# A change to a kernel

A Trainium2 kernel in raw Bass. Each change is traced through the code before it is run; then its result is given, and at the end why.

## The inputs

From the reference program:

~~~python
kernel_name = 'mk_vit_tower_cls_d2_tok_img768_r4_c0331a'
~~~

The reference program's inputs, by name, type and shape:

~~~text
x: float32 [4, 3, 64, 64]
cls_tok: float32 [1, 1, 192]
L0_tok_W0: float32 [64, 48]
L0_tok_b0: float32 [64]
L0_tok_W1: float32 [64, 192]
L0_tok_b1: float32 [64]
L0_tok_W2: float32 [64, 768]
L0_tok_b2: float32 [64]
L0_tok_Wf: float32 [192, 192]
L0_tok_bf: float32 [192]
L0_tok_idx0: int32 [4096]
L0_tok_idx1: int32 [1024]
L0_tok_idx2: int32 [256]
L0_attn_sc_token: float32 [1, 196, 192]
L0_attn_W_qkv: float32 [192, 576]
L0_attn_W_proj: float32 [192, 192]
L0_attn_b_proj: float32 [192]
L0_ffn_phi: float32 [192, 32, 32]
L0_ffn_scale: float32 [1]
L0_ffn_w1: float32 [32, 192, 768]
L0_ffn_b1: float32 [32, 768]
L0_ffn_w2: float32 [32, 768, 192]
L0_ffn_b2: float32 [32, 192]
L1_attn_w_in: float32 [576, 192]
L1_attn_b_in: float32 [576]
L1_attn_w_sf: float32 [576, 3]
L1_attn_b_sf: float32 [576]
L1_attn_h: float32 [48, 512]
L1_attn_norm_w: float32 [192]
L1_attn_w_out: float32 [192, 192]
L1_attn_b_out: float32 [192]
L1_ffn_router_w: float32 [192, 8]
L1_ffn_wi: float32 [8, 192, 768]
L1_ffn_wo: float32 [8, 768, 192]
~~~

## The kernel

This version passes the check below. Parts that the changes do not touch are left out, as marked.

~~~python
from contextlib import ExitStack
import concourse.bass as bass
from concourse import mybir
STAGES = 5
P = 128
B = 4
D = 192
DC = 2
DK = D // DC
NP_ = 256
JT = NP_ // P
TAIL = B * JT
NT = TAIL + 1
L = NP_ + 1
QUAD = 32
# ... lines 16 to 21 left out
AXX = mybir.AxisListType.X
ds = bass.ds
def bc(ap, axis, n):
    v = ap.unsqueeze(axis)
    return v.broadcast_to([*v.shape[:axis], n, *v.shape[axis + 1:]])
# ... lines 27 to 30 left out
        self.ps = ctx.enter_context(nc.psum_tensor("banks", [P, 8, 512], F32))
        self.ident = self.sb("ident", [P, P])
        self.h = self.sb("h", [P, NT, D])
        self.xn = self.sb("xn", [P, NT, D])
        self.xt = self.sb("xt", [DK, DC, NT * P])
# ... lines 36 to 40 left out
        self.ones = self.sb("ones", [P, P])
        self.s_half, self.s_ones = self.sem("half_ready"), self.sem("ones_ready")
        self.preload = []
        self.s_ident = self.sem("ident_loaded")
    def sb(self, name, shape, dt=F32, ctx=None):
        return (ctx or self.ctx).enter_context(self.nc.sbuf_tensor(name, shape, dt))
    def sem(self, name):
        s = self.nc.alloc_semaphore(name=name)
        if self.in_stage:
            self.stage_sems.append(s)
        return s
class Norm:
# ... lines 53 to 59 left out
        self.turned = k.sem(f"{tag}_norm_turned")
        self.xt_ready = k.sem(f"{tag}_norm_xt_ready")
# ... lines 62 to 78 left out
    def tensor(self, pe, src_ready=None):
        k = self.k
        src_ready = src_ready or self.normed
        for t in range(NT):
            pe.wait_ge(src_ready, t + 1)
            for c in range(DC):
                at = (t % 2) * 2 * P + c * P
# ... lines 86 to 88 left out
    def scalar(self, act):
        k = self.k
        for g in range((NT + 1) // 2):
            n = min(2, NT - 2 * g)
            act.wait_ge(self.turned, 2 * g + n)
            act.activation(
                k.xt[:, :, 2 * g * P:(2 * g + n) * P].rearrange("p c (t q) -> p t c q", t=n),
                k.ps[0:DK, g, 0:2 * n * P].rearrange("p (t c q) -> p t c q", t=n, c=DC),
                ACT.Copy).then_inc(self.xt_ready, 1)
NORM_BANKS = (NT + 1) // 2
# ... lines 99 to 102 left out
def stage_tok(k, a):
    nc, ps = k.nc, k.ps
    with ExitStack() as st:
        def sb(name, shape, dt=F32):
            return k.sb(name, shape, dt, st)
# ... lines 108 to 133 left out
        cls_in = k.sem("tok_cls_loaded")
# ... lines 135 to 144 left out
        with nc.Block() as block:
            @block.sync
            def _(sp):
# ... lines 148 to 150 left out
                sp.dma_start(k.ident[:, :], a["ident"]).then_inc(k.s_ident, 16)
# ... lines 152 to 161 left out
                for b in range(B):
                    sp.dma_start(k.h[QUAD * b:QUAD * b + 1, TAIL, :], a["cls"]).then_inc(cls_in, 16)
                for dst, src, loaded in k.preload:
                    sp.dma_start(dst, src).then_inc(loaded, 16)
                sp.wait_ge(cls_in, 16 * B)
            @block.gpsimd
            def _(pool):
                pool.memset(k.h[:, TAIL, :], 0.0).then_inc(cls_zero, 1)
                pool.memset(k.half[:, :], -0.5).then_inc(k.s_half, 1)
                pool.memset(k.ones[:, :], 1.0).then_inc(k.s_ones, 1)
# ... lines 172 to 185 left out
            def _(pe):
# ... lines 187 to 206 left out
                for b in range(B):
                    mm = pe.transpose(ps[0:96, 5, b * P:(b + 1) * P],
                                      g1b[:, b, :], k.ident[:, :])
# ... lines 210 to 220 left out
                for i in range(2):
                    pe.wait_ge(by0, i + 1)
                    for b in range(B):
                        mm = pe.transpose(ps[0:48, i, b * P:(b + 1) * P],
                                          g0b[:, i, b, :], k.ident[:, :])
# ... lines 226 to 232 left out
                for t in range(TAIL):
                    b, j = t // JT, t % JT
# ... lines 235 to 241 left out
            def _(act):
                for i in range(2):
                    act.wait_ge(tr2, i + 1)
                    act.activation(x2t[:, i, :, :].rearrange("p b q -> p (b q)"), ps[0:48, i, :],
                                   ACT.Copy).then_inc(xt2, 1)
                act.wait_ge(zm2, 1)
                for i in range(2):
                    act.activation(z2[:, 2 * i:2 * i + 2, :].rearrange("p b d -> p (b d)"),
                                   ps[0:16, 3 + i, 0:2 * D], ACT.Copy).then_inc(zr2, 1)
                act.wait_ge(zm1, 1)
                for i in range(2):
                    act.activation(z1[0:64, 2 * i:2 * i + 2, :].rearrange("p b d -> p (b d)"),
                                   ps[0:64, 6 + i, 0:2 * D], ACT.Copy).then_inc(zr1, 1)
                act.wait_ge(ym0, 2)
                act.activation(y0t[:, 512:1024], ps[0:E_TOK, 5, :], ACT.Identity,
                               bias=tb[:, 0:1]).then_inc(yr0[1], 1)
            @block.vector
            def _(dve):
                dve.wait_ge(ym2, 1)
                dve.tensor_scalar(y2t[:, :], ps[0:E_TOK, 2, 0:64], tb[:, 2:3], None,
                                  ALU.add).then_inc(yr2, 1)
# ... lines 263 to 269 left out
                dve.tensor_scalar(y1t[:, :], ps[0:E_TOK, 2, 256:512], tb[:, 1:2], None,
                                  ALU.add).then_inc(yr1, 1)
                for i in range(2):
                    dve.wait_ge(got0[i], 256)
                    dve.tensor_copy(g0b[:, i, :, :].rearrange("p b (g c) -> p b g c", c=3),
                                    g0[:, i, :, :].rearrange("p g (b c) -> p b g c", b=B)
                                    ).then_inc(by0, 1)
                for i in range(2):
                    dve.wait_ge(tr0, i + 1)
                    dve.tensor_copy(
                        x0t[:, :].rearrange("p (b j q) -> p b j q", b=B, j=2)[:, :, i, :],
                        ps[0:48, i, :].rearrange("p (b q) -> p b q", b=B)).then_inc(xt0, 1)
                dve.wait_ge(ym0, 1)
                dve.tensor_scalar(y0t[:, 0:512], ps[0:E_TOK, 2, :], tb[:, 0:1], None,
                                  ALU.add).then_inc(yr0[0], 1)
                for b in range(B):
                    dve.wait_ge(hm, JT * (b + 1))
                    dve.tensor_copy(k.h[:, JT * b:JT * b + JT, :].rearrange("p t d -> p (t d)"),
                                    ps[:, (3, 4, 6, 7)[b], 0:JT * D]).then_inc(hr, 1)
def store(k, out):
    stored = k.sem("out_stored")
    with k.nc.Block() as block:
        @block.sync
        def _(sp):
            for b in range(B):
                sp.dma_start(out[b, 1:L, :].rearrange("(j p) d -> p j d", p=P),
                             k.h[:, JT * b:JT * (b + 1), :]).then_inc(stored, 16)
                sp.dma_start(out[b, 0:1, :], k.h[QUAD * b:QUAD * b + 1, TAIL, :]).then_inc(stored, 16)
            sp.wait_ge(stored, 16 * 2 * B)
# ... lines 299 to 536 stand in the diff
    def rows(w):
        return w.reshape(DC, DK, -1).transpose(1, 0, 2)
    def quarters(w):
        o = np.zeros((D, HEADS, QUAD), w.dtype)
# ... lines 541 to 555 stand in the diff
ES = EX * SL
HID = 768
HJ = HID // P
R = P // SL
EC = EX // R
L2_TINY = 1e-24
def alloc_soft(k, a, st):
    k.w1 = [k.sb(f"soft_w1_{r}", [DK, DC, HID], F32, st) for r in range(R)]
    k.w2 = [k.sb(f"soft_w2_{r}", [P, HJ, D], F32, st) for r in range(R)]
    k.b1 = k.sb("soft_b1", [P, EX, HJ], F32, st)
    k.b2 = k.sb("soft_b2", [EX, D], F32, st)
    k.scale = k.sb("soft_scale", [DK, 1], F32, st)
    k.s_w = [k.sem(f"soft_w_loaded{r}") for r in range(R)]
    k.s_soft = k.sem("soft_small_loaded")
    k.preload += [(k.b1[:, :, :], a["sb1"], k.s_soft), (k.b2[:, :], a["sb2"], k.s_soft),
                  (k.scale[:, :], a["sscale"].broadcast_to([DK, 1]), k.s_soft)]
    for r in range(R):
        k.preload += [(k.w1[r][:, :, :], a["sw1"][r], k.s_w[r]), (k.w2[r][:, :, :], a["sw2"][r], k.s_w[r])]
def stage_soft(k, a):
    nc, ps = k.nc, k.ps
    with ExitStack() as st:
        slots = k.sb("slots", [DK, DC, EX, B * SL], F32, st)
        cwt = k.sb("combine_t", [P, EC, NT * P], F32, st)
        cst = k.sb("expert_share_t", [EX, NT * P], F32, st)
        soft_dispatch(k, a, slots, cwt, cst)
        soft_experts(k, a, slots, cwt, cst)
def soft_dispatch(k, a, slots, cwt, cst):
    nc, ps = k.nc, k.ps
    ORDER = [TAIL, *range(TAIL)]
    with ExitStack() as st:
        def sb(name, shape, dt=F32):
            return k.sb(name, shape, dt, st)
# ... lines 588 to 609 left out
        norm = Norm(k, "soft")
# ... lines 611 to 615 left out
        logit, me_r, ngm_r, sub, exped, f0_r = (
            k.sem(f"soft_{n}") for n in ("logits", "expert_max", "max", "shifted", "exp", "max_factor"))
        se_r, fs_r, zi_r, f_r, cs_r, dw_r, cw_r, g_r = (
            k.sem(f"soft_{n}") for n in ("sums", "weighted_sums", "zinv", "f", "share", "dw", "cw", "g"))
# ... lines 620 to 622 left out
        with nc.Block() as block:
# ... lines 624 to 627 left out
            def _(pool):
                pool.memset(half[:, :], -0.5).then_inc(half_r, 1)
                norm.gpsimd(pool)
# ... lines 631 to 635 left out
                for n, t in enumerate(ORDER):
# ... lines 637 to 641 left out
                    pool.tensor_tensor(cw[:, n % 2, :].rearrange("p (e s) -> p e s", e=EX),
                                       ex[:, n % 2, :].rearrange("p (e s) -> p e s", e=EX),
                                       bc(f[:, t, :], 2, SL), ALU.mult).then_inc(cw_r, 1)
            @block.tensor
            def _(pe):
                pe.wait_ge(sq_r, 2)
                for c in range(2):
                    for d in range(DC):
                        mm = pe.matmul(ps[0:DK, 5 + c, :], k.ones[0:DK, 0:DK],
# ... lines 651 to 654 left out
                pe.wait_ge(norm.xt_ready, NORM_BANKS)
# ... lines 656 to 664 left out
                def turn(n):
                    pe.wait_ge(cw_r, n + 1)
                    if n >= 1:
                        pe.wait_ge(cwt_r, 2 * n)
                    for e in range(EC):
                        mm = pe.transpose(ps[:, 4 + e // 4, (e % 4) * P:(e % 4 + 1) * P],
                                          cw[:, n % 2, e * P:(e + 1) * P], k.ident[:, :])
                    mm.then_inc(cw_t, 1)
                def slot_inputs(b):
                    pe.wait_ge(dw_r, 2 * b + 3)
                    for q in range(4):
# ... lines 676 to 684 left out
                        row = slice(QUAD * b, QUAD * b + 1)
# ... lines 686 to 701 left out
            def _(act):
# ... lines 703 to 705 left out
                for t in range(NT):
                    act.wait_ge(norm.normed, t + 1)
                    act.activation(dw[:, 0, 0:D], k.xn[:, t, :], ACT.Square,
                                   accum_out=ss[:, t:t + 1]).then_inc(ss_r, 1)
                    act.wait_ge(ss_r, t + 1)
                norm.scalar(act)
                for n in range(NT):
                    t = ORDER[n]
                    act.wait_ge(sub, n + 1)
                    act.activation(ex[:, n % 2, :], ex[:, n % 2, :], ACT.Exp).then_inc(exped, 1)
                    act.wait_ge(ngm_r, n + 1)
                    act.activation(f0[:, t, :], me[:, t, :], ACT.Exp,
                                   bias=ngm[:, t:t + 1]).then_inc(f0_r, 1)
                    act.wait_ge(cw_t, n + 1)
                    for c in range(2):
                        act.activation(cwt[:, 4 * c:4 * c + 4, t * P:(t + 1) * P],
                                       ps[:, 4 + c, :].rearrange("p (e q) -> p e q", e=4),
                                       ACT.Copy).then_inc(cwt_r, 1)
# ... lines 724 to 737 left out
            def _(dve):
# ... lines 739 to 754 left out
                def shift(n):
# ... lines 756 to 766 left out
                    dve.tensor_reduce(ngm[:, t:t + 1], me[:, t, :], AXX, ALU.max,
                                      negate=True).then_inc(ngm_r, 1)
# ... lines 769 to 794 left out
def soft_experts(k, a, slots, cwt, cst):
    nc, ps = k.nc, k.ps
    with ExitStack() as st:
# ... lines 798 to 803 left out
        with nc.Block() as block:
# ... lines 805 to 812 left out
            def _(pe):
# ... lines 814 to 847 left out
                for b in range(B):
                    at = TAIL * P + QUAD * b
# ... lines 850 to 854 left out
            def _(act):
                with act.Fori(0, EC) as i:
                    for r in range(R):
                        for j in range(HJ):
                            if j % 3 == 0:
                                act.wait_ge(l1, (i * R + r) * 2 + j // 3 + 1)
                            ins = act.activation(
                                hid[:, r % 2, j, :],
                                ps[:, 2 * (r % 2) + j // 3, (j % 3) * P:(j % 3 + 1) * P], ACT.Gelu,
                                bias=k.b1[:, ds(i * R + r, 1), j])
# ... lines 865 to 867 left out
            def _(dve):
# ... lines 869 to 876 left out
                for g in range(TAIL // 2):
                    dve.wait_ge(comb, 2 * g + 2)
                    hh = k.h[:, 2 * g:2 * g + 2, :].rearrange("p t d -> p (t d)")
                    dve.tensor_tensor(hh, hh, ps[:, g, 0:2 * D], ALU.add).then_inc(added, 1)
                for b in range(B):
                    dve.wait_ge(comb_c, b + 1)
                    hh = k.h[QUAD * b:QUAD * b + 1, TAIL, :]
# ... lines 884 to 909 left out
def hyena_inputs(k, a, xs):
    nc, ps = k.nc, k.ps
    with ExitStack() as st:
        def sb(name, shape, dt=F32):
            return k.sb(name, shape, dt, st)
# ... lines 915 to 923 left out
        norm = Norm(k, "hy")
# ... lines 925 to 928 left out
        with nc.Block() as block:
# ... lines 930 to 943 left out
            def _(pe):
                norm.tensor(pe)
                pe.wait_ge(w_in, 80)
                for b in range(B):
                    if b == 3:
                        pe.wait_ge(norm.xt_ready, NORM_BANKS)
                    for j in range(JT):
                        for d in range(DC):
                            at = (j * DC + d) * P
# ... lines 953 to 971 left out
                def turn(q):
                    pe.wait_ge(c2, q + 1)
                    if q >= 1:
                        pe.wait_ge(xr, 3 * q)
                    main, cls = (1, 0) if q < 2 else (0, NP_)
                    for j in range(JT):
                        for b in range(B):
                            mm = pe.transpose(ps[:, 6 + j, b * DK:(b + 1) * DK],
                                              uc[:, q % 2, b, main + j * P:main + (j + 1) * P],
                                              k.ident[0:DK, 0:DK])
                    for b in range(B):
                        mm = pe.matmul(ps[0:1, 3 * (q % 2) + 2, P + b * DK:P + (b + 1) * DK],
                                       uc[:, q % 2, b, cls:cls + 1], k.ident[0:DK, 0:DK], start=True, stop=True)
                    mm.then_inc(tm, 1)
# ... lines 986 to 992 left out
            def _(act):
# ... lines 994 to 1001 left out
                def bias(q):
                    u, main, cls = (uf, 3, 2) if q < 2 else (ub, 0, NP_)
# ... lines 1004 to 1030 left out
            def _(dve):
# ... lines 1032 to 1034 left out
                for q in range(UC):
# ... lines 1036 to 1039 left out
                    u, at = (uf, (0, 1, 2)) if q < 2 else (ub, (2, 1, 0))
# ... lines 1041 to 1048 left out
def hyena_mix(k, a, xs):
    nc, ps = k.nc, k.ps
    (x0, x0c), (x1, x1c), (xv, xvc) = xs
    GN = HG * B
    with ExitStack() as st:
        def sb(name, shape, dt=F32):
            return k.sb(name, shape, dt, st)
# ... lines 1056 to 1073 left out
        ms_r, mse_r, rms_r, yn_r, yn_t, yt_r, proj, h1, h2 = (
# ... lines 1075 to 1077 left out
        with nc.Block() as block:
# ... lines 1079 to 1114 left out
            def _(pe):
# ... lines 1116 to 1138 left out
                for t in range(NT):
                    pe.wait_ge(yn_r, t + 1)
                    for d in range(DC):
                        at = (t % 2) * 2 * P + d * P
# ... lines 1143 to 1238 left out
    nc, ps = k.nc, k.ps
    with ExitStack() as st:
        def sb(name, shape, dt=F32):
            return k.sb(name, shape, dt, st)
        rw = sb("router_w", [DK, DC, SE])
        tri = sb("before", [P, P])
# ... lines 1245 to 1250 left out
        zeros = sb("zeros", [P, D])
# ... lines 1252 to 1276 left out
        norm = Norm(k, "switch")
        c_in, zero, cleared = (k.sem(f"switch_{n}") for n in ("consts_loaded", "zeros_ready", "scratch_clear"))
# ... lines 1279 to 1591 left out
~~~

## The check

Each version is built for the chip and then run in the instruction-level simulator with its race detector on. The run must end, and the outputs must be finite and agree with the reference within bounds. A version can fail by a data race, a semaphore race, a deadlock, NaN or inf, wrong values, a read of memory that it has not written, or a refusal by the build. The simulator fills memory that was never written with NaN and refuses most reads of bytes that still belong to an earlier tile.

## Change 1, to the kernel above

~~~diff
--- before.py
+++ after.py
@@ -299,238 +299,380 @@
 HEADS = 12
 DH = D // HEADS
 HC = 3
+HG4 = 4
 SC = 196
 NK = L + SC
-KT = 4
-KR = -(-NK // KT)
-NKP = KT * KR
-STEPS = HEADS * JT + 1
+VW = QUAD
+K_TILES = ((0, P), (P, P), (2 * P, 99), (2 * P + 98, 99))
+V_ROWS = (P, P, 98, 99)
+CHUNKS = B * HC
+N_ATTN_W = 8 + B
 def alloc_attn(k, a, st):
     k.wq = k.sb("wq", [DK, DC, HC * P], F32, st)
     k.wk = k.sb("wk", [DK, DC, HC * P], F32, st)
     k.wv = k.sb("wv", [DK, DC, D], F32, st)
-    k.wp = k.sb("wp", [DK, DC, D], F32, st)
-    k.bp = k.sb("bp", [1, D], F32, st)
-    k.head_of_row = k.sb("head_of_row", [P, HC, HEADS], F32, st)
-    k.head_dims = k.sb("head_dims", [HEADS, D], F32, st)
-    k.xb = k.sb("xb", [DK, DC, NKP], F32, st)
+    k.wp = k.sb("wp", [P, HC, D], F32, st)
+    k.head_mask = k.sb("head_mask", [P, HC, QUAD], F32, st)
+    k.sum_of_row = k.sb("sum_of_row", [P, P], F32, st)
+    k.one_row = k.sb("one_row", [P, 1], F32, st)
+    k.sct = k.sb("sct", [DK, DC, SC], F32, st)
+    k.x2 = k.sb("x2", [DK, DC, B, 98], F32, st)
     k.s_attn_w = k.sem("attn_weights_loaded")
     k.preload += [(dst, a[n], k.s_attn_w) for dst, n in (
         (k.wq[:, :, :], "wq"), (k.wk[:, :, :], "wk"), (k.wv[:, :, :], "wv"), (k.wp[:, :, :], "wp"),
-        (k.bp[:, :], "bp"), (k.head_of_row[:, :, :], "head_of_row"),
-        (k.head_dims[:, :], "head_dims"), (k.xb[:, :, L:NKP], "sct"))]
+        (k.head_mask[:, :, :], "head_mask"), (k.sum_of_row[:, :], "sum_of_row"),
+        (k.one_row[:, :], "one_row"), (k.sct[:, :, :], "sct"))]
+    for b in range(B):
+        k.preload += [(k.x2[:, :, b, 1:98], a["sct"][:, :, 0:97], k.s_attn_w)]
 def stage_attn(k, a):
     nc, ps = k.nc, k.ps
     with ExitStack() as st:
         def sb(name, shape, dt=F32):
             return k.sb(name, shape, dt, st)
-        qt = sb("qt", [P, HC, L])
-        kt = sb("kt", [P, HC, NKP])
-        vt = sb("vt", [KR, KT, D])
-        qc = sb("qc", [P, HC, HEADS])
-        prob = sb("prob", [P, 3, NKP])
-        pt = sb("pt", [KR, 3, KT * P])
-        nmax = sb("nmax", [P, STEPS])
-        rsum = sb("rsum", [P, STEPS])
-        rinv = sb("rinv", [P, STEPS])
-        on = sb("on", [P, JT, D])
-        oc = sb("oc", [HEADS, D])
-        ot = sb("ot", [DK, JT, DC, P])
-        otc = sb("otc", [DK, DC, P])
+        xq = sb("xq", [DK, DC, B, L])
+        qt = sb("qt", [P, HC, B, L])
+        kt = sb("kt", [P, HC, B, NK])
+        vt = sb("vt", [P, 3 * B + 1, HEADS * VW])
+        qc = sb("qc", [P, HC, B, QUAD])
+        nmc = sb("nmc", [P, 1])
+        pcr = sb("pcr", [P, NK])
+        pct = sb("pct", [P, 4, P])
+        nm = sb("nm", [P, 2, JT, P])
+        qa = sb("qa", [P, 2, NP_])
+        pt = sb("pt", [P, 4, 2, 2, L])
+        oc = sb("oc", [P, 2, L])
+        rinv = sb("rinv", [P, 2, JT, HG4])
+        rwide = sb("rwide", [P, 2, JT, P])
+        ot = sb("ot", [P, 2, HC, NP_])
+        clso = sb("clso", [P, B, HC])
+        rcls = sb("rcls", [P, CHUNKS])
+        otc = sb("otc", [P, HC, P])
         norm = Norm(k, "attn")
-        xb_r = k.sem("attn_xb_ready")
-        zero = k.sem("attn_pads_zero")
-        q_m, k_m, v_m = (k.sem(f"attn_{n}_product") for n in "qkv")
-        q_r, k_r, v_r = (k.sem(f"attn_{n}_ready") for n in "qkv")
-        qc_r = k.sem("attn_cls_q_ready")
-        score, negmax, exped = (k.sem(f"attn_{n}") for n in ("scores", "negmax", "exp"))
-        turned, pt_r, pv = (k.sem(f"attn_{n}") for n in ("probs_turned", "pt_ready", "pv"))
-        rinv_r, on_r, on_t, ot_r = (k.sem(f"attn_{n}") for n in ("rinv", "out_scaled", "out_turned", "ot"))
-        otc_m, otc_r, proj, h_r = (k.sem(f"attn_{n}") for n in ("cls_turned", "cls_ot", "proj", "h_added"))
-        proj_c = k.sem("attn_cls_proj")
-        LAG = 2
+        zero, ones_r = k.sem("attn_pads_zero"), k.sem("attn_v_ones")
+        xq_r, x2_r = k.sem("attn_xq_ready"), k.sem("attn_x2_ready")
+        ksc_m, v3_m, ksc_r, v3_r = (k.sem(f"attn_{n}") for n in ("ksc", "v3", "ksc_ready", "v3_ready"))
+        q_m, k_m, v_m, v2_m = (k.sem(f"attn_{n}_product") for n in ("q", "k", "v", "v2"))
+        q_r, k_r, v_r, v2_r = (k.sem(f"attn_{n}_ready") for n in ("q", "k", "v", "v2"))
+        qc_r, sc_m, nmc_r, pcr_r, pct_m, pct_r = (
+            k.sem(f"attn_cls_{n}") for n in ("q", "scores", "negmax", "exp", "turned", "pt"))
+        score, maxed, mrow, qa_r = (k.sem(f"attn_{n}") for n in ("scores", "negmax", "max_rows", "q_less_max"))
+        scored_t, exped, cls_in, pv = (k.sem(f"attn_{n}") for n in ("scores_t", "exp", "cls_columns", "pv"))
+        oc_r, clso_r, sums_t, rinv_r, rwide_r, rinv_b, ot_r = (
+            k.sem(f"attn_{n}") for n in ("out_copied", "cls_out", "sums_turned", "rinv", "rinv_wide",
+                                         "rinv_spread", "ot"))
+        proj, h_r = k.sem("attn_proj"), k.sem("attn_h_added")
+        csum, rcls_r, otc_r, proj_c = (k.sem(f"attn_cls_{n}") for n in ("sums", "rinv", "ot", "proj"))
         with nc.Block() as block:
             @block.gpsimd
             def _(pool):
-                pool.memset(prob[:, :, NK:NKP], 0.0).then_inc(zero, 1)
+                pool.memset(vt[:, :, :], 0.0).then_inc(zero, 1)
+                pool.memset(nm[:, :, :, :], 0.0).then_inc(zero, 1)
                 pool.memset(otc[:, :, :], 0.0).then_inc(zero, 1)
+                pool.wait_ge(zero, 3)
+                pool.memset(vt[:, :, DH:HEADS * VW:VW], 1.0).then_inc(ones_r, 1)
                 norm.gpsimd(pool)
+                def widen(n):
+                    pool.wait_ge(rinv_r, n + 1)
+                    pool.tensor_copy(rwide[:, n % 2, :, :].rearrange("p j (g q) -> p j g q", g=HG4),
+                                     bc(rinv[:, n % 2, :, :], 3, QUAD)).then_inc(rwide_r, 1)
+                for n in range(CHUNKS):
+                    b, c = n // HC, n % HC
+                    for i in range(4):
+                        g, t = i // 2 * 2, i % 2 * 2
+                        s, kr = 4 * n + i, P if i % 2 == 0 else 99
+                        if s == 0:
+                            pool.wait_ge(pct_r, 2)
+                        if s >= 4:
+                            pool.wait_ge(pv, s - 3)
+                        at = QUAD * b + 4 * c + g
+                        pool.tensor_copy(pt[0:kr, s % 4, :, :, NP_],
+                                         pct[0:kr, t:t + 2, at:at + 2].rearrange("p t g -> p g t")
+                                         ).then_inc(cls_in, 1)
+                        if i == 0 and n >= 1:
+                            widen(n - 1)
+                    pool.wait_ge(oc_r, n + 1)
+                    pool.tensor_copy(clso[:, b, c:c + 1], oc[:, n % 2, NP_:L]).then_inc(clso_r, 1)
+                widen(CHUNKS - 1)
             @block.tensor
             def _(pe):
+                pe.wait_ge(k.s_attn_w, 16 * N_ATTN_W)
+                for c in range(HC):
+                    for d in range(DC):
+                        mm = pe.matmul(ps[:, 5 + c, 0:SC], k.wk[:, d, c * P:(c + 1) * P], k.sct[:, d, :],
+                                       start=d == 0, stop=d == DC - 1)
+                    mm.then_inc(ksc_m, 1)
+                for d in range(DC):
+                    mm = pe.matmul(ps[0:99, 5, 256:256 + D], k.sct[:, d, 97:SC], k.wv[:, d, :],
+                                   start=d == 0, stop=d == DC - 1)
+                mm.then_inc(v3_m, 1)
                 norm.tensor(pe)
-                pe.wait_ge(k.s_attn_w, 16 * 8)
-                pe.wait_ge(k.s_ones, 1)
-                pe.wait_ge(zero, 2)
-                pe.wait_ge(norm.xt_ready, NORM_BANKS)
-                with pe.Fori(0, B) as i:
-                    pe.wait_ge(xb_r, i * 2 + 2)
+                for b in range(B):
+                    if b == 0:
+                        pe.wait_ge(xq_r, NORM_BANKS)
+                        pe.wait_ge(x2_r, 1)
+                        pe.wait_ge(ksc_r, HC)
+                        pe.wait_ge(v3_r, 1)
                     for c in range(HC):
+                        if b > 0:
+                            pe.wait_ge(q_r, (b - 1) * HC + c + 1)
                         for d in range(DC):
-                            mm = pe.matmul(ps[:, c, 0:L], k.wq[:, d, c * P:(c + 1) * P],
-                                           k.xb[:, d, 0:L], start=d == 0, stop=d == DC - 1)
+                            mm = pe.matmul(ps[:, c, 0:L], k.wq[:, d, c * P:(c + 1) * P], xq[:, d, b, :],
+                                           start=d == 0, stop=d == DC - 1)
                         mm.then_inc(q_m, 1)
                     for c in range(HC):
+                        if b > 0:
+                            pe.wait_ge(k_r, (b - 1) * HC + c + 1)
                         for d in range(DC):
-                            mm = pe.matmul(ps[:, 3 + c, 0:NKP], k.wk[:, d, c * P:(c + 1) * P],
-                                           k.xb[:, d, :], start=d == 0, stop=d == DC - 1)
+                            mm = pe.matmul(ps[:, 3 + c, 0:L], k.wk[:, d, c * P:(c + 1) * P], xq[:, d, b, :],
+                                           start=d == 0, stop=d == DC - 1)
                         mm.then_inc(k_m, 1)
-                    for t in range(KT):
+                    if b > 0:
+                        pe.wait_ge(v_r, b)
+                    for t in range(JT):
                         for d in range(DC):
-                            mm = pe.matmul(ps[0:KR, 6 + t // 2, (t % 2) * D:(t % 2 + 1) * D],
-                                           k.xb[:, d, t * KR:(t + 1) * KR], k.wv[:, d, :],
-                                           start=d == 0, stop=d == DC - 1)
-                        mm.then_inc(v_m, 1)
-                    def scores(s):
-                        h, j = s // JT, s % JT
-                        c, g = h // 4, h % 4
-                        if s < 3:
-                            pe.wait_ge(q_r, i * HC + HC)
-                            pe.wait_ge(k_r, i * HC + HC)
-                        else:
-                            pe.wait_ge(exped, i * STEPS + s - 2)
-                        if s < STEPS - 1:
-                            row = slice(QUAD * g, QUAD * g + DH)
-                            pe.matmul(ps[:, s % 3, 0:NK], qt[row, c, j * P:(j + 1) * P],
-                                      kt[row, c, 0:NK], start=True, stop=True).then_inc(score, 1)
-                        else:
-                            pe.wait_ge(qc_r, i + 1)
-                            for c in range(HC):
-                                mm = pe.matmul(ps[0:HEADS, s % 3, 0:NK], qc[:, c, :], kt[:, c, 0:NK],
-                                               start=c == 0, stop=c == HC - 1)
-                            mm.then_inc(score, 1)
-                    def turn(s):
-                        pe.wait_ge(exped, i * STEPS + s + 1)
-                        if s >= 3:
-                            pe.wait_ge(pt_r, i * STEPS + s - 2)
-                        for t in range(KT):
-                            mm = pe.transpose(ps[0:KR, 3 + s % 3, t * P:(t + 1) * P],
-                                              prob[:, s % 3, t * KR:(t + 1) * KR], k.ident[:, :])
-                        mm.then_inc(turned, 1)
-                    def values(s):
-                        pe.wait_ge(pt_r, i * STEPS + s + 1)
-                        if s == 0:
-                            pe.wait_ge(v_r, i * 2 + 2)
-                        h, j = s // JT, s % JT
-                        for t in range(KT):
-                            if s < STEPS - 1:
-                                mm = pe.matmul(ps[:, 6 + j, h * DH:(h + 1) * DH],
-                                               pt[:, s % 3, t * P:(t + 1) * P],
-                                               vt[:, t, h * DH:(h + 1) * DH],
-                                               start=t == 0, stop=t == KT - 1)
-                            else:
-                                mm = pe.matmul(ps[0:HEADS, 6, 256:256 + D],
-                                               pt[:, s % 3, t * P:t * P + HEADS], vt[:, t, :],
-                                               start=t == 0, stop=t == KT - 1)
-                        mm.then_inc(pv, 1)
-                    for s in range(STEPS + LAG + 1):
-                        if s < STEPS:
-                            scores(s)
-                        if 0 <= s - LAG < STEPS:
-                            turn(s - LAG)
-                        if s - LAG - 1 >= 0:
-                            values(s - LAG - 1)
-                    pe.wait_ge(on_r, i * 3 + 3)
+                            mm = pe.matmul(ps[:, 6, t * D:(t + 1) * D], xq[:, d, b, t * P:(t + 1) * P],
+                                           k.wv[:, d, :], start=d == 0, stop=d == DC - 1)
+                    mm.then_inc(v_m, 1)
+                    if b > 0:
+                        pe.wait_ge(v2_r, b)
                     for d in range(DC):
-                        mm = pe.matmul(ps[0:DK, 4, d:d + 1], oc[:, d * DK:(d + 1) * DK],
-                                       k.ones[0:HEADS, 0:1], start=True, stop=True)
-                    mm.then_inc(otc_m, 1)
+                        mm = pe.matmul(ps[0:98, 7, 0:D], k.x2[:, d, b, :], k.wv[:, d, :],
+                                       start=d == 0, stop=d == DC - 1)
+                    mm.then_inc(v2_m, 1)
+                pe.wait_ge(q_r, HC * B)
+                pe.wait_ge(k_r, HC * B)
+                pe.wait_ge(v_r, B)
+                pe.wait_ge(v2_r, B)
+                pe.wait_ge(zero, 3)
+                pe.wait_ge(ones_r, 1)
+                def scores(n, i):
+                    b, c, j = n // HC, n % HC, i // 2
+                    if 4 * n + i >= 1:
+                        pe.wait_ge(maxed, 4 * n + i)
+                    for q in range(2):
+                        g = i % 2 * 2 + q
+                        row = slice(QUAD * g, QUAD * g + DH)
+                        mm = pe.matmul(ps[:, q, 0:NK], qt[row, c, b, j * P:(j + 1) * P], kt[row, c, b, :],
+                                       start=True, stop=True)
+                    mm.then_inc(score, 1)
+                def max_rows(n):
+                    pe.wait_ge(maxed, 4 * n + 4)
+                    if n >= 2:
+                        pe.wait_ge(ot_r, n - 1)
+                    if n >= 4 and n % HC == 1:
+                        pe.wait_ge(h_r, n // HC)
                     for j in range(JT):
-                        for d in range(DC):
-                            at = (j * DC + d) * P
-                            mm = pe.transpose(ps[0:DK, 3, at:at + P], on[:, j, d * DK:(d + 1) * DK],
-                                              k.ident[:, :])
-                    mm.then_inc(on_t, 1)
-                    pe.wait_ge(ot_r, i + 1)
+                        mm = pe.matmul(ps[:, 7, j * P:(j + 1) * P], nm[:, n % 2, j, :], k.ident[:, :],
+                                       start=True, stop=True)
+                    mm.then_inc(mrow, 1)
+                def scores_t(n, i):
+                    b, c, s = n // HC, n % HC, 4 * n + i
+                    if i == 0:
+                        pe.wait_ge(qa_r, n + 1)
+                    if s >= 2:
+                        pe.wait_ge(exped, s - 1)
+                    for u in range(2):
+                        at, kr = K_TILES[i % 2 * 2 + u]
+                        for q in range(2):
+                            g = i // 2 * 2 + q
+                            row = slice(QUAD * g, QUAD * g + DH + 1)
+                            mm = pe.matmul(ps[0:kr, 2 + s % 2 * 2 + q, u * NP_:(u + 1) * NP_],
+                                           kt[row, c, b, at:at + kr], qa[row, n % 2, :], start=True, stop=True)
+                    mm.then_inc(scored_t, 1)
+                def values(n, i):
+                    b, c, s = n // HC, n % HC, 4 * n + i
+                    pe.wait_ge(exped, s + 1)
+                    pe.wait_ge(cls_in, s + 1)
+                    if i == 0 and n >= 1:
+                        pe.wait_ge(oc_r, n)
+                    for u in range(2):
+                        t = i % 2 * 2 + u
+                        tile, vr = 3 * b + t if t < 3 else 3 * B, V_ROWS[t]
+                        for q in range(2):
+                            g = i // 2 * 2 + q
+                            at = (4 * c + g) * VW
+                            mm = pe.matmul(ps[QUAD * g:QUAD * (g + 1), 6, 0:L], vt[0:vr, tile, at:at + VW],
+                                           pt[0:vr, s % 4, q, u, :], start=t == 0, stop=t == 3)
+                    mm.then_inc(pv, 1)
+                def turn_sums(n):
+                    pe.wait_ge(oc_r, n + 1)
+                    pe.wait_ge(qa_r, min(n + 2, CHUNKS))
+                    if n % HC == 0 and n >= HC:
+                        pe.wait_ge(h_r, n // HC)
                     for j in range(JT):
-                        out = ps[:, 5, j * D:(j + 1) * D]
-                        for d in range(DC):
-                            pe.matmul(out, ot[:, j, d, :], k.wp[:, d, :], start=d == 0, stop=False)
-                        mm = pe.matmul(out, k.ones[0:1, :], k.bp[:, :], start=False, stop=True)
+                        mm = pe.transpose(ps[:, 7, j * P:(j + 1) * P], oc[:, n % 2, j * P:(j + 1) * P],
+                                          k.ident[:, :])
+                    mm.then_inc(sums_t, 1)
+                def spread(n):
+                    pe.wait_ge(rwide_r, n + 1)
+                    for j in range(JT):
+                        mm = pe.matmul(ps[:, 7, NP_ + j * P:NP_ + (j + 1) * P], rwide[:, n % 2, j, :],
+                                       k.ident[:, :], start=True, stop=True)
+                    mm.then_inc(rinv_b, 1)
+                def project(b):
+                    pe.wait_ge(ot_r, HC * (b + 1))
+                    for j in range(JT):
+                        for c in range(HC):
+                            mm = pe.matmul(ps[:, 7, j * D:(j + 1) * D], ot[:, b % 2, c, j * P:(j + 1) * P],
+                                           k.wp[:, c, :], start=c == 0, stop=c == HC - 1)
                     mm.then_inc(proj, 1)
-                pe.wait_ge(otc_r, B)
-                out = ps[:, 4, 0:D]
-                for d in range(DC):
-                    pe.matmul(out, otc[:, d, :], k.wp[:, d, :], start=d == 0, stop=False)
-                pe.matmul(out, k.ones[0:1, :], k.bp[:, :], start=False, stop=True).then_inc(proj_c, 1)
+                pe.wait_ge(qc_r, 1)
+                for c in range(HC):
+                    for b in range(B):
+                        mm = pe.matmul(ps[QUAD * b:QUAD * (b + 1), 6, 0:NK], qc[:, c, b, :], kt[:, c, b, :],
+                                       start=c == 0, stop=c == HC - 1)
+                mm.then_inc(sc_m, 1)
+                for i in range(4):
+                    scores(0, i)
+                pe.wait_ge(pcr_r, 1)
+                for t in range(4):
+                    at, kr = K_TILES[t]
+                    mm = pe.transpose(ps[0:kr, 7, t * P:(t + 1) * P], pcr[:, at:at + kr], k.ident[:, :])
+                mm.then_inc(pct_m, 1)
+                pe.wait_ge(pct_r, 2)
+                max_rows(0)
+                for n in range(CHUNKS + 1):
+                    for i in range(4):
+                        if n + 1 < CHUNKS:
+                            scores(n + 1, i)
+                        if n < CHUNKS:
+                            scores_t(n, i)
+                        if i == 0 and n >= 1:
+                            turn_sums(n - 1)
+                        if i >= 1 and n < CHUNKS:
+                            values(n, i - 1)
+                        if i == 2 and n >= 1:
+                            spread(n - 1)
+                        if i == 3 and n >= 1 and n % HC == 0:
+                            project(n // HC - 1)
+                    if n + 1 < CHUNKS:
+                        max_rows(n + 1)
+                    if n < CHUNKS:
+                        values(n, 3)
+                pe.wait_ge(clso_r, CHUNKS)
+                pe.matmul(ps[:, 6, 0:CHUNKS], k.sum_of_row[:, :], clso[:, :, :].rearrange("p b c -> p (b c)"),
+                          start=True, stop=True).then_inc(csum, 1)
+                pe.wait_ge(otc_r, 1)
+                for c in range(HC):
+                    mm = pe.matmul(ps[:, 5, 0:D], otc[:, c, :], k.wp[:, c, :], start=c == 0, stop=c == HC - 1)
+                mm.then_inc(proj_c, 1)
             @block.scalar
             def _(act):
-                norm.scalar(act)
-                with act.Fori(0, B) as i:
+                act.wait_ge(k.s_attn_w, 16 * N_ATTN_W)
+                act.wait_ge(v3_m, 1)
+                for c in range(HC):
+                    act.wait_ge(ksc_m, c + 1)
+                    act.activation(kt[:, c, :, L:NK], bc(ps[:, 5 + c, 0:SC], 1, B), ACT.Identity,
+                                   bias=k.one_row[:, 0:1]).then_inc(ksc_r, 1)
+                act.wait_ge(ones_r, 1)
+                act.activation(vt[0:99, 3 * B, :].rearrange("p (h v) -> p h v", v=VW)[:, :, 0:DH],
+                               ps[0:99, 5, 256:256 + D].rearrange("p (h v) -> p h v", v=DH),
+                               ACT.Copy).then_inc(v3_r, 1)
+                for g in range(B):
+                    act.wait_ge(norm.turned, 2 * g + 2)
+                    act.activation(xq[:, :, g, 0:NP_].rearrange("p c (t q) -> p t c q", t=JT),
+                                   ps[0:DK, g, :].rearrange("p (t c q) -> p t c q", t=JT, c=DC),
+                                   ACT.Copy).then_inc(xq_r, 1)
+                act.wait_ge(norm.turned, NT)
+                cls = ps[0:DK, B, 0:2 * P].rearrange("p (c q) -> p c q", c=DC)[:, :, 0:P:QUAD]
+                act.activation(xq[:, :, :, NP_], cls, ACT.Copy).then_inc(xq_r, 1)
+                act.activation(k.x2[:, :, :, 0], cls, ACT.Copy).then_inc(x2_r, 1)
+                for b in range(B):
                     for c in range(HC):
-                        act.wait_ge(q_m, i * HC + c + 1)
-                        act.activation(qt[:, c, :], ps[:, c, 0:L], ACT.Copy,
+                        act.wait_ge(q_m, b * HC + c + 1)
+                        act.activation(qt[:, c, b, :], ps[:, c, 0:L], ACT.Copy,
                                        scale=DH ** -0.5).then_inc(q_r, 1)
-                    for t in range(2):
-                        act.wait_ge(v_m, i * KT + 2 * t + 2)
-                        act.activation(vt[:, 2 * t:2 * t + 2, :].rearrange("p t d -> p (t d)"),
-                                       ps[0:KR, 6 + t, 0:2 * D], ACT.Copy).then_inc(v_r, 1)
-                    for s in range(STEPS):
-                        n = P if s < STEPS - 1 else HEADS
-                        act.wait_ge(negmax, i * STEPS + s + 1)
-                        if s >= 3:
-                            act.wait_ge(turned, i * STEPS + s - 2)
-                        act.activation(prob[0:n, s % 3, 0:NK], ps[0:n, s % 3, 0:NK], ACT.Exp,
-                                       bias=nmax[0:n, s:s + 1],
-                                       accum_out=rsum[0:n, s:s + 1]).then_inc(exped, 1)
-                    act.wait_ge(on_t, i + 1)
-                    act.activation(ot[:, :, :, :].rearrange("p j c q -> p (j c q)"), ps[0:DK, 3, :],
-                                   ACT.Copy).then_inc(ot_r, 1)
+                    act.wait_ge(v_m, b + 1)
+                    act.activation(
+                        vt[:, 3 * b:3 * b + 2, :].rearrange("p t (h v) -> p t h v", v=VW)[:, :, :, 0:DH],
+                        ps[:, 6, 0:JT * D].rearrange("p (t h v) -> p t h v", t=JT, v=DH),
+                        ACT.Copy).then_inc(v_r, 1)
+                act.wait_ge(nmc_r, 1)
+                act.activation(pcr[:, :], ps[:, 6, 0:NK], ACT.Exp, bias=nmc[:, 0:1]).then_inc(pcr_r, 1)
+                act.wait_ge(pct_m, 1)
+                act.activation(pct[:, 0:2, :], ps[:, 7, 0:2 * P].rearrange("p (t q) -> p t q", t=2),
+                               ACT.Copy).then_inc(pct_r, 1)
+                act.activation(pct[0:99, 2:4, :], ps[0:99, 7, 2 * P:4 * P].rearrange("p (t q) -> p t q", t=2),
+                               ACT.Copy).then_inc(pct_r, 1)
+                for n in range(CHUNKS):
+                    for i in range(4):
+                        s, kr = 4 * n + i, P if i % 2 == 0 else 99
+                        act.wait_ge(scored_t, s + 1)
+                        if s >= 4:
+                            act.wait_ge(pv, s - 3)
+                        at = 2 + s % 2 * 2
+                        act.activation(pt[0:kr, s % 4, :, :, 0:NP_],
+                                       ps[0:kr, at:at + 2, :].rearrange("p g (t q) -> p g t q", t=2),
+                                       ACT.Exp).then_inc(exped, 1)
+                    act.wait_ge(pv, 4 * n + 4)
+                    if n >= 2:
+                        act.wait_ge(ot_r, n - 1)
+                        act.wait_ge(clso_r, n - 1)
+                    act.activation(oc[:, n % 2, :], ps[:, 6, 0:L], ACT.Copy).then_inc(oc_r, 1)
             @block.vector
             def _(dve):
                 norm.vector(dve)
-                dve.wait_ge(norm.xt_ready, NORM_BANKS)
-                dve.wait_ge(k.s_attn_w, 16 * 8)
-                dve.wait_ge(zero, 2)
-                with dve.Fori(0, B) as i:
-                    dve.tensor_copy(k.xb[:, :, 0:NP_], k.xt[:, :, ds(i * NP_, NP_)]).then_inc(xb_r, 1)
-                    dve.tensor_copy(k.xb[:, :, NP_:L],
-                                    k.xt[:, :, ds(i * QUAD + TAIL * P, 1)]).then_inc(xb_r, 1)
+                dve.wait_ge(k.s_attn_w, 16 * N_ATTN_W)
+                dve.wait_ge(zero, 3)
+                dve.wait_ge(ones_r, 1)
+                for b in range(B):
                     for c in range(HC):
-                        dve.wait_ge(k_m, i * HC + c + 1)
-                        dve.tensor_copy(kt[:, c, :], ps[:, 3 + c, 0:NKP]).then_inc(k_r, 1)
-                    dve.wait_ge(q_r, i * HC + HC)
-                    dve.tensor_tensor(qc[:, :, :], qt[:, :, NP_:L].broadcast_to([P, HC, HEADS]),
-                                      k.head_of_row[:, :, :], ALU.mult).then_inc(qc_r, 1)
-                    def copy(s):
-                        n = P if s < STEPS - 1 else HEADS
-                        dve.wait_ge(turned, i * STEPS + s + 1)
-                        if s >= 3:
-                            dve.wait_ge(pv, i * STEPS + s - 2)
-                        dve.tensor_copy(
-                            pt[:, s % 3, :].rearrange("p (t q) -> p t q", t=KT)[:, :, 0:n],
-                            ps[0:KR, 3 + s % 3, :].rearrange("p (t q) -> p t q", t=KT)[:, :, 0:n]
-                        ).then_inc(pt_r, 1)
-                    for s in range(STEPS + LAG):
-                        if s < STEPS:
-                            n = P if s < STEPS - 1 else HEADS
-                            dve.wait_ge(score, i * STEPS + s + 1)
-                            dve.tensor_reduce(nmax[0:n, s:s + 1], ps[0:n, s % 3, 0:NK], AXX, ALU.max,
-                                              negate=True).then_inc(negmax, 1)
-                        if s >= LAG:
-                            copy(s - LAG)
-                    dve.wait_ge(exped, i * STEPS + STEPS)
-                    dve.reciprocal(rinv[:, 0:STEPS - 1], rsum[:, 0:STEPS - 1]).then_inc(rinv_r, 1)
-                    dve.reciprocal(rinv[0:HEADS, STEPS - 1:STEPS],
-                                   rsum[0:HEADS, STEPS - 1:STEPS]).then_inc(rinv_r, 1)
-                    dve.wait_ge(rinv_r, i * 2 + 2)
-                    dve.wait_ge(pv, i * STEPS + STEPS)
-                    for j in range(JT):
-                        dve.tensor_tensor(
-                            on[:, j, :].rearrange("p (h d) -> p h d", h=HEADS),
-                            ps[:, 6 + j, 0:D].rearrange("p (h d) -> p h d", h=HEADS),
-                            bc(rinv[:, j:STEPS - 1:JT], 2, DH), ALU.mult).then_inc(on_r, 1)
-                    dve.scalar_tensor_tensor(oc[:, :], ps[0:HEADS, 6, 256:256 + D],
-                                             rinv[0:HEADS, STEPS - 1:STEPS], k.head_dims[:, :],
-                                             ALU.mult, ALU.mult).then_inc(on_r, 1)
-                    dve.wait_ge(otc_m, i + 1)
-                    dve.tensor_copy(otc[:, :, ds(i * QUAD, 1)],
-                                    ps[0:DK, 4, 0:DC].unsqueeze(2)).then_inc(otc_r, 1)
-                    dve.wait_ge(proj, i + 1)
-                    dve.tensor_tensor(k.h[:, ds(i * JT, JT), :], k.h[:, ds(i * JT, JT), :],
-                                      ps[:, 5, 0:JT * D].rearrange("p (j d) -> p j d", j=JT),
-                                      ALU.add).then_inc(h_r, 1)
+                        dve.wait_ge(k_m, b * HC + c + 1)
+                        dve.tensor_scalar(kt[:, c, b, 0:L], ps[:, 3 + c, 0:L], k.one_row[:, 0:1], None,
+                                          ALU.add).then_inc(k_r, 1)
+                    dve.wait_ge(v2_m, b + 1)
+                    dve.tensor_copy(
+                        vt[0:98, 3 * b + 2, :].rearrange("p (h v) -> p h v", v=VW)[:, :, 0:DH],
+                        ps[0:98, 7, 0:D].rearrange("p (h v) -> p h v", v=DH)).then_inc(v2_r, 1)
+                dve.wait_ge(q_r, HC * B)
+                dve.tensor_tensor(qc[:, :, :, :], bc(k.head_mask[:, :, :], 2, B),
+                                  bc(qt[:, :, :, NP_], 3, QUAD), ALU.mult).then_inc(qc_r, 1)
+                def negmax(n, i):
+                    s, j, p = 4 * n + i, i // 2, i % 2
+                    dve.wait_ge(score, s + 1)
+                    if n >= 2:
+                        dve.wait_ge(mrow, n - 1)
+                    at = QUAD * 2 * p + DH
+                    dve.tensor_reduce(nm[:, n % 2, j, at:at + QUAD + 1:QUAD], ps[:, 0:2, 0:NK], AXX, ALU.max,
+                                      negate=True).then_inc(maxed, 1)
+                def less_max(n):
+                    dve.wait_ge(mrow, n + 1)
+                    dve.tensor_tensor(qa[:, n % 2, :], qt[:, n % HC, n // HC, 0:NP_], ps[:, 7, 0:NP_],
+                                      ALU.add).then_inc(qa_r, 1)
+                dve.wait_ge(sc_m, 1)
+                dve.tensor_reduce(nmc[:, 0:1], ps[:, 6, 0:NK], AXX, ALU.max, negate=True).then_inc(nmc_r, 1)
+                for i in range(4):
+                    negmax(0, i)
+                less_max(0)
+                for n in range(CHUNKS + 1):
+                    for i in range(4):
+                        if n + 1 < CHUNKS:
+                            negmax(n + 1, i)
+                        if i == 0 and n >= 1:
+                            m = n - 1
+                            dve.wait_ge(sums_t, m + 1)
+                            sums = ps[:, 7, 0:NP_].rearrange("p (j g q) -> p j g q", j=JT, g=HG4)[:, :, :, DH]
+                            dve.reciprocal(rinv[:, m % 2, :, :], sums).then_inc(rinv_r, 1)
+                        if i == 2 and n >= 1:
+                            m = n - 1
+                            dve.wait_ge(rinv_b, m + 1)
+                            dve.tensor_tensor(ot[:, m // HC % 2, m % HC, :], oc[:, m % 2, 0:NP_],
+                                              ps[:, 7, NP_:2 * NP_], ALU.mult).then_inc(ot_r, 1)
+                        if i == 3 and n >= 1 and n % HC == 0:
+                            b = n // HC - 1
+                            dve.wait_ge(proj, b + 1)
+                            hh = k.h[:, b * JT:(b + 1) * JT, :]
+                            dve.tensor_tensor(hh, hh, ps[:, 7, 0:JT * D].rearrange("p (j d) -> p j d", j=JT),
+                                              ALU.add).then_inc(h_r, 1)
+                    if n + 1 < CHUNKS:
+                        less_max(n + 1)
+                dve.wait_ge(csum, 1)
+                dve.reciprocal(rcls[:, :], ps[:, 6, 0:CHUNKS]).then_inc(rcls_r, 1)
+                dve.wait_ge(rcls_r, 1)
+                dve.tensor_tensor(otc[:, :, 0:P:QUAD], clso[:, :, :].rearrange("p b c -> p c b"),
+                                  rcls[:, :].rearrange("p (b c) -> p c b", b=B), ALU.mult).then_inc(otc_r, 1)
                 dve.wait_ge(proj_c, 1)
-                dve.tensor_tensor(k.h[:, TAIL, :], k.h[:, TAIL, :], ps[:, 4, 0:D],
+                dve.tensor_tensor(k.h[:, TAIL, :], k.h[:, TAIL, :], ps[:, 5, 0:D],
                                   ALU.add).then_inc(h_r, 1)
 def layout_attn(i):
     import numpy as np
@@ -541,15 +683,20 @@
         o[:, :, :DH] = w.reshape(D, HEADS, DH)
         return rows(o.reshape(D, HC * P))
     w = i["L0_attn_W_qkv"]
-    sct = np.zeros((D, NKP - L), np.float32)
-    sct[:, :SC] = i["L0_attn_sc_token"][0].T
-    head = np.zeros((P, HC, HEADS), np.float32)
+    wp = np.zeros((HC, HG4, QUAD, D), np.float32)
+    wp[:, :, :DH] = i["L0_attn_W_proj"].reshape(HC, HG4, DH, D)
+    wp[0, 0, DH] = i["L0_attn_b_proj"]
+    mask = np.zeros((P, HC, QUAD), np.float32)
     for h in range(HEADS):
-        head[QUAD * (h % 4):QUAD * (h % 4) + DH, h // 4, h] = 1
+        mask[QUAD * (h % 4):QUAD * (h % 4) + DH, h // 4, h] = 1
+    row = np.arange(P)
+    sums = (row[:, None] == row[None, :] // QUAD * QUAD + DH).astype(np.float32)
     return {
         "wq": quarters(w[:, 0:D]), "wk": quarters(w[:, D:2 * D]), "wv": rows(w[:, 2 * D:]),
-        "wp": rows(i["L0_attn_W_proj"]), "bp": i["L0_attn_b_proj"].reshape(1, D), "sct": rows(sct),
-        "head_of_row": head, "head_dims": np.repeat(np.eye(HEADS, dtype=np.float32), DH, axis=1),
+        "wp": wp.reshape(HC, P, D).transpose(1, 0, 2),
+        "sct": rows(np.ascontiguousarray(i["L0_attn_sc_token"][0].T)),
+        "head_mask": mask, "sum_of_row": sums,
+        "one_row": (row % QUAD == DH).astype(np.float32).reshape(P, 1),
     }
 EX = 32
 SL = 32
~~~

### Trace

1. Inventory, in diff order.
- Constants: `HG4`, `VW = 32`, `K_TILES`, `V_ROWS`, `CHUNKS = 12` and `N_ATTN_W = 12` replace `KT`, `KR`, `NKP`, `STEPS`.
- `alloc_attn`: `wp` becomes [128,3,192]. `head_mask`, `sum_of_row`, `one_row`, `sct` and `x2` are new, with four extra DMAs into `x2`. `xb`, `bp`, `head_of_row`, `head_dims` go.
- `stage_attn` buffers: all batches of `xq`, `qt`, `kt`, `vt` are kept. `pt` has 4 slots; `nm`, `qa`, `oc`, `rinv`, `rwide`, `ot` have 2.
- gpsimd: memsets, class columns into `pt`, `widen`, `clso`.
- tensor: shared-token K and V in banks 5-7, then q banks 0-2, k 3-5, v 6, v2 7; then, in the chunk loop, scores in 0-1, transposed scores in 2-5, values in 6, everything else in 7.
- scalar and vector: matching evacuations. `norm.scalar` is dropped.
- `layout_attn`: new `wp`, mask, sums and `one_row`.

2. Preload count and token tiling. Eight pairs plus B = 4 gives 12, and all three waits are `16 * N_ATTN_W` = 192. NK = 257+196 = 453. Tiles start at 0, 128, 256, 354 with 128, 128, 99, 99 rows. Token 354 is in both last tiles, but `V_ROWS` takes 98 from the third (256..353) and 99 from the fourth (354..452). `x2` holds the class token and sct 0..96, 98 rows; v3 uses `sct[:, d, 97:SC]`, 99 rows. Each token counts once.

3. Space. Stage buffers per partition: xq 8224, qt 12336, kt 21744, vt 19968, qc 1536, pcr 1812, pct 2048, nm 2048, qa 2048, pt 16448, oc 2056, rwide 2048, ot 6144, otc 1536, small ones 164: 100160. Attention weights are 15588. Printed persistent tensors are about 24 KB and the soft weights about 44.5 KB. The sum is near 184400 of the roughly 208 KiB (212992) that the Trainium skill gives. Lines 36-40 are left out, but about 28 KB remain.

4. Start of the stage. PE writes K products to banks 5, 6, 7 and v3 to bank 5, columns 256:448. Can ACT read bank 5 while v3 is written? ACT has `act.wait_ge(v3_m, 1)` first, so no. v3's start flag clears bits, not the finished ksc data. The norm transposes use banks 0-4. ACT's `xq_r` rises 4+1 = 5 = `NORM_BANKS`, and `x2_r` covers the second read of bank 4. At b == 0 PE waits for both and for `ksc_r`, `v3_r`. For b > 0 every bank has its own wait, for example `(b - 1) * HC + c + 1`.

5. Who writes each byte read? `kt[..., L:NK]` comes from ACT with shape [128,4,196] on both sides; `kt[..., 0:L]` comes from DVE. Both add `one_row`, so row 32g+16, zero from the padded weights, becomes 1. `vt` is cleared whole. The ones memset waits `zero` 3, touches 12 columns per tile, and ACT and DVE write only columns 0:DH of each 32 after `ones_r`. `xq[..., NP_]` and `x2[..., 0]` come from bank 4 at columns 0, 32, 64, 96, shape [96,2,4]. The DMAs fill `x2` 1:98. No gap is found.

6. Class scores. For each c, four M=32 products go to quadrants of bank 6, started at c == 0. Does one quadrant's start clear another's partial sum? The Trainium skill's PSUM page says zero regions are bank × quadrant and groups in different quadrants are independent. Unused mask columns give score 0 and exp 1, finite. DVE reads the bank first, ACT after `nmc_r`, and PE waits `pcr_r` before the first values matmul there.

7. Maximum and scores. Chunk 0, i=0: heads 0 and 1 to banks 0 and 1; `negmax` writes nm columns 16 and 48. i=1 writes 80 and 112 (`80:113:32`). PE waits `maxed` 4n+i before each rewrite, which also separates different row tiles in one bank. `max_rows` places -max in row 32g+16 and `qa` adds it. The 17-row matmul then gives k·q - max, and Exp is at most about 1. nm slot reuse waits `mrow` n-1. For n=2 that is `max_rows(0)`, the slot's earlier reader. qa(n+1) overwrites the slot of chunk n-1, but `mrow` n+2 follows those matmuls, and the Trainium skill states that MATMULs complete in program order.

8. Banks 2-5 and `pt`. s=0 uses banks 2,3; s=1 uses 4,5; s=2 waits `exped` 1. Within one s, u=0 and u=1 use the same row tile per bank, so there is no row-tile collision. `pt` slot s%4: ACT and pool both wait `pv` s-3, and they write disjoint columns (0:256 and 256). `values` waits `exped` and `cls_in`. Odd i writes 99 rows; 98 or 99 are read.

9. Values. Each g accumulates t=0..3 in its own quadrant of bank 6. At i=2, g=2 starts without touching quadrants 0 and 1. `oc_r` n is waited before chunk n begins. All four quadrants and 257 columns are written before ACT copies. `oc` slot reuse waits `ot_r` and `clso_r` at n-1. `ot(n-2)` follows `turn_sums(n-2)` through `sums_t`, so that read is covered too.

10. Bank 7 is the tight place. PE order in iteration n: turn_sums(n-1), spread(n-1), project if n%3==0, max_rows(n+1). DVE: reciprocal(n-1), ot(n-1), h add, less_max(n+1).
- turn_sums(n-1) waits `qa_r` n+1, so less_max(n) is done.
- spread waits `rwide_r` n, which comes through `rinv_r` from the reciprocal's read.
- project(0) at n=3 waits `ot_r` 3, so ot(2) has read 256:512.
- max_rows(4) waits `ot_r` 3 and `h_r` 4//3 = 1. max_rows(7) waits 2, max_rows(10) waits 3.
- max_rows(1) has no `ot_r` wait; its last reader is less_max(0), and scores_t(0,0) already made PE wait `qa_r` 1.
- Before max_rows(0), PE waits `pct_r` 2.
No overlap with a reader is left.

11. Cycle check at n=5. DVE negmax(6,0) needs score 25, issued before turn_sums(4). That needs `oc_r` 5: ACT needs `pv` 20, issued at the end of n=4, plus `ot_r` 3 and `clso_r` 3, older. Pool does cls_in 21, then widen(4) needing `rinv_r` 5, which follows `sums_t` 5. values(5,0) and (5,1) need cls_in 21 and 22, and nothing there waits for spread(4). values(5,3) needs cls_in 24, whose pool wait is `pv` 20. No cycle. Last trip n=12: turn_sums(11) waits `qa_r` min(13,12) = 12. The final `widen(CHUNKS - 1)` supplies `rwide_r` 12, and project(3) meets `proj` 4.

12. Double buffers `rinv` and `rwide`. reciprocal(m) overwrites what widen(m-2) read. `sums_t` m+1 follows spread(m-2) on PE, which waited `rwide_r` m-1. widen(m) overwrites what spread(m-2) read, and spread(m-2) precedes turn_sums(m). Both close.

13. Arithmetic of the tail. Row 16 of `ot` is sum × 1/sum = 1, so `wp[0, 0, DH]` adds the bias once. The class path divides by the `sum_of_row` product, and `otc` columns 0, 32, 64, 96 carry the batches. Padding rows of tile TAIL no longer get the bias and stay 0. The attention norm already handled such zero rows from the memset. The soft stage's own use is left out, though `L2_TINY` stands there.

14. Operand forms. `qc` has three free dims on each operand, `[3,4,32]`, which fits the skill's three 3-D patterns if partition is apart. Pool touches only SBUF, DVE takes one PSUM tensor per instruction, and matmul widths reach 453 at most. Starts lie at 0, 32, 64 or 96.

15. Weighing. No certain fault was met. The riskiest new access is max_rows(n+1) overwriting bank 7 after project, closed by `pe.wait_ge(h_r, n // HC)` and `pe.wait_ge(ot_r, n - 1)`. Remaining doubt lies in left-out lines, the operand form of `qc` and the zero tail rows. The forecast is a pass.

Verdict before the run: it passes the check (chance of passing: 84 in 100).

### Result

The version failed with a data race.

~~~text
PsumBankConflict: PSUM bank conflict (core 0): PE WRITE(banks) and the earlier DVE READ(banks) both use PSUM bank 7, partitions 0-31, and nothing orders them: the earlier instruction is DVE instruction #144 and engine PE is only synchronized with DVE instructions through #143.
Prior Instruction I-2103 : DVE TensorTensor wait:S[attn_rinv_spread]>=11 out=[dt.float32@ot_set+1024:[[1536, 128], [1, 256]]] in=[dt.float32@oc_set:[[514, 128], [1, 256]], dt.float32@banks_set+3840:[[4096, 128], [1, 256]]] op=AluOpType.mult  update:S[attn_ot]++1
Current Instruction I-1552 :  PE Matmult wait:S[attn_q_less_max]>=12 out=[dt.float32@banks_set+3584:[[4096, 128], [1, 128]]] in=[dt.float32@ident_set:[[128, 128], [1, 128]], dt.float32@oc_set+257:[[514, 128], [1, 128]]] start_tensor_calc=True stop_tensor_calc=True is_transpose=True tile_size=(128, 128) tile_position=(0, 0) 
~~~

## Trying a fix

The PE transpose waits `attn_q_less_max` >= 12 and reads `oc` slot 1, so it is `turn_sums(11)`. The DVE read waits `attn_rinv_spread` >= 11: it is `ot(10)`, reading bank 7, columns 256:512. Normally `qa_r` n + 2 comes from `less_max(n + 1)`, which DVE issues after `ot(n - 1)`. In `pe.wait_ge(qa_r, min(n + 2, CHUNKS))` the cap leaves 12, supplied by `less_max(11)` in trip 10, whereas `ot(10)` is in trip 11, which has no `less_max(12)`. Disjoint columns do not help within one bank. The repair can make PE wait for `ot_r` 11, the increment of that very read. `turn_sums` is the place, being the first bank 7 write after `spread(10)`. `max_rows` and `project` already wait on `ot_r`.

~~~diff
--- before.py
+++ after.py
@@ -498,4 +498,6 @@
                     pe.wait_ge(oc_r, n + 1)
                     pe.wait_ge(qa_r, min(n + 2, CHUNKS))
+                    if n >= 1:
+                        pe.wait_ge(ot_r, n)
                     if n % HC == 0 and n >= HC:
                         pe.wait_ge(h_r, n // HC)
~~~

`ot_r` reaches n with `ot(n - 1)`, so `turn_sums(11)` now follows the reported read. No deadlock arises: `ot(10)` needs only `spread(10)`, which PE issued one trip earlier, and for smaller n the `qa_r` wait already implied the same. No memory is added. What remains is the tail that the message hid: `project(3)`, the class sums and the projection in bank 5, each with its own wait, and the final values with zero tail rows in the soft stage. Chance of passing: 89 in 100.

The patched version passed the check.

The pass confirms that waiting for `ot_r` in `turn_sums` orders the reported pair, and the check found no second fault behind it; the patched version was not run on a chip. It cures the fault. For n = 1 to 10 the new wait asks for nothing that `qa_r` had not given, so only the last trip gains order, and no part of the change is lost. The wait could also stand before the call `turn_sums(n - 1)`.

## Why change 1 failed

The deciding rule is that a PE write and a DVE read of one PSUM bank and quadrant need an order between them, whatever their columns; it comes from the Trainium skill's PSUM page. Before the change the scaled outputs were read from banks 6 and 7, and `pe.wait_ge(on_r, i * 3 + 3)` stood before every later PE write.

By that page, a real overlap raises a hardware error and the reader mostly gets wrong data. The work between them makes overlap unlikely here (not run), but no semaphore forbids it.

The trace in hindsight. The forecast of a pass was wrong. Step 10 failed. It wrote "turn_sums(n-1) waits `qa_r` n+1, so less_max(n) is done" and concluded "No overlap with a reader is left". The count holds up to n = 11; at n = 12 the cap leaves 12 in place of 13. The step also tested that wait only against the `less_max` read, never against the `ot` read of the preceding chunk, which uses bank 7 as well.

Step 11 did work out the last trip, "min(13,12) = 12", but only as a question of deadlock. A wait that can be met is not yet a wait that protects. Asking which DVE instruction raises `qa_r` to 12, and in which trip the last earlier `ot` read falls, would have shown the gap from printed lines alone.

Step 15 then named max_rows(n+1) as the riskiest access, which is soundly covered, and so passed over the capped wait.

To carry over. When software-pipelined code caps a semaphore wait with `min(...)`, find which instruction raises the capped value on the last trip. Then check it against every earlier access that another engine makes to the same PSUM bank and quadrant, since bank and quadrant count and columns do not.
